# A change to a kernel

A Trainium2 kernel in raw Bass. Each change is traced through the code before it is run; then its result is given, and at the end why.

## The inputs

From the reference program:

~~~python
kernel_name = 'mk_macaron_d4_jaxref_r8_278f67'
~~~

The reference program's inputs, by name, type and shape:

~~~text
L0_attn_x: float32 [1, 2048, 128]
L0_attn_Wq: float32 [128, 1024]
L0_attn_Wk: float32 [128, 256]
L0_attn_Wv: float32 [128, 256]
L0_attn_Wconv: float32 [1536, 4]
L0_attn_Wa: float32 [128, 16]
L0_attn_Walpha: float32 [128, 16]
L0_attn_Wb: float32 [128, 4]
L0_attn_A_log: float32 [16]
L0_attn_dt_bias: float32 [16]
L0_attn_norm_w: float32 [64]
L0_attn_Wo: float32 [1024, 128]
L0_ffn_router_w: float32 [8, 128]
L0_ffn_router_b: float32 [8]
L0_ffn_expert_w: float32 [8, 128, 128]
L0_ffn_expert_b: float32 [8, 128]
L1_attn_W_in: float32 [128, 384]
L1_attn_b_in: float32 [384]
L1_attn_W_out: float32 [128, 128]
L1_attn_b_out: float32 [128]
L1_ffn_rw1: float32 [128, 128]
L1_ffn_rb1: float32 [128]
L1_ffn_rw2: float32 [128, 8]
L1_ffn_rb2: float32 [8]
L1_ffn_we1: float32 [8, 128, 512]
L1_ffn_be1: float32 [8, 512]
L1_ffn_we2: float32 [8, 512, 128]
L1_ffn_be2: float32 [8, 128]
L2_attn_guidance_trajectories: float32 [64, 128]
L2_ffn_router_gate: float32 [8, 128]
L2_ffn_w_gate: float32 [8, 512, 128]
L2_ffn_router_up: float32 [8, 128]
L2_ffn_w_up: float32 [8, 512, 128]
L2_ffn_router_down: float32 [8, 512]
L2_ffn_w_down: float32 [8, 128, 512]
L3_attn_a: float32 [128]
L3_attn_b: float32 [128]
L3_attn_w_out: float32 [128, 128]
L3_attn_b_out: float32 [128]
L3_ffn_router_w: float32 [128, 16]
L3_ffn_wg_r: float32 [16, 128, 32]
L3_ffn_wu_r: float32 [16, 128, 32]
L3_ffn_wd_r: float32 [16, 32, 128]
L3_ffn_wg_s: float32 [2, 128, 64]
L3_ffn_wu_s: float32 [2, 128, 64]
L3_ffn_wd_s: float32 [2, 64, 128]
~~~

## The kernel

This version passes the check below. Parts that the changes do not touch are left out, as marked.

~~~python
import numpy as np
import concourse.bass as bass
from concourse import mybir
from contextlib import ExitStack
F32 = mybir.dt.float32
BF16 = mybir.dt.bfloat16
ACT = mybir.ActivationFunctionType
ALU = mybir.AluOpType
AX = mybir.AxisListType
P = 128
D = 128
T = 2048
# ... lines 13 to 25 left out
        self.sem, self.start = sem, LEAD
    def at(self, n):
        return n + (self.start + 1)
class Later:
    def __init__(self, counter, by):
        self.counter, self.by, self.sem = counter, by, counter.sem
    def at(self, n):
        return self.counter.at(n + self.by)
# ... lines 34 to 72 left out
class Norm:
    def __init__(self, k, st, xn, ring=None, variance_bank=1, early=False, later=0, centre_bank=0, ln="ln", copied_later=0, apart=False):
        self.k, self.xn, self.ring, self.early, self.apart = k, xn, ring, early, apart
        self.bank0, self.bank1, self.ln = k.bank[centre_bank], k.bank[variance_bank], ln
        self.square, self.sd = st("ln_square", [P, TB]), st("ln_sd", [P, P])
        self.centred = Later(k.counter(ln + "_centred"), later)
        self.squared = Later(k.counter(ln + "_squared"), later)
        self.variance = Later(k.counter(ln + "_variance"), later)
        self.deviation = Later(k.counter(ln + "_deviation"), later)
        self.inverted = Later(k.counter(ln + "_inverted"), later)
        self.spread = Later(k.counter(ln + "_spread"), later)
        self.normed = Later(k.counter(ln + "_normed"), later)
        self.copied = Later(k.counter("ln_copied"), copied_later)
# ... lines 86 to 91 left out
    def pe_centre(self, pe, n):
        if self.apart:
            pass
        elif self.early:
            pe.wait_ge(self.copied.sem, self.copied.at(n - 1))
        else:
            pe.wait_ge(self.normed.sem, self.normed.at(n - 1))
        pe.matmul(self.bank0[:, :], self.k.centre[:, :], self.k.x[:, bass.ts(n, TB)],
                  start=True, stop=True).then_inc(self.centred.sem, 1)
    def act_square(self, act, n):
        act.wait_ge(self.centred.sem, self.centred.at(n))
        act.activation(self.square[:, :], self.bank0[:, :], ACT.Square).then_inc(self.squared.sem, 1)
        copy = act.activation(self.here(n), self.bank0[:, :], ACT.Copy)
        if self.early:
            copy.then_inc(self.copied.sem, 1)
    def pe_variance(self, pe, n):
        if self.early and not self.apart:
            pe.wait_ge(self.normed.sem, self.normed.at(n - 1))
        pe.wait_ge(self.squared.sem, self.squared.at(n))
        for j in range(TPB):
            mm = pe.matmul(self.bank1[32 * j:32 * j + 32, 0:P], self.k.mean[:, 0:32], self.square[:, j * P:(j + 1) * P],
                           start=True, stop=True)
        mm.then_inc(self.variance.sem, 1)
    def act_deviation(self, act, n):
        act.wait_ge(self.variance.sem, self.variance.at(n))
        act.activation(self.sd[:, :], self.bank1[:, 0:P], ACT.Sqrt,
                       bias=self.k.ln_eps[:, :]).then_inc(self.deviation.sem, 1)
    def dve_invert(self, dve, n):
        dve.wait_ge(self.deviation.sem, self.deviation.at(n))
        dve.reciprocal(self.sd[:, :], self.sd[:, :]).then_inc(self.inverted.sem, 1)
    def pe_spread(self, pe, n):
        pe.wait_ge(self.inverted.sem, self.inverted.at(n))
        for j in range(TPB):
            mm = pe.matmul(self.bank1[:, j * P:(j + 1) * P], self.k.ident[:, 32 * j:32 * j + 1].to_broadcast([P, P]),
                           self.sd[:, :], start=True, stop=True)
        mm.then_inc(self.spread.sem, 1)
    def dve_norm(self, dve, n, scale=None):
        dve.wait_ge(self.spread.sem, self.spread.at(n))
# ... lines 130 to 134 left out
        last.then_inc(self.normed.sem, 1)
class Route:
# ... lines 137 to 160 left out
        for i, (router, tokens) in enumerate(layers):
# ... lines 162 to 171 left out
    def pe_by_token(self, pe, n):
        pe.wait_ge(self.logits_out.sem, self.logits_out.at(n))
        pe.transpose(self.bank1[:, 0:P], self.logT[:, :], self.k.ident[:, :]).then_inc(self.by_token.sem, 1)
# ... lines 175 to 179 left out
    def dve_choose(self, dve, n, half=False):
# ... lines 181 to 184 left out
        dve.wait_ge(self.by_token.sem, self.by_token.at(n))
# ... lines 186 to 279 left out
class Dispatch:
# ... lines 281 to 296 left out
    def pe_by_token(self, pe, n):
        pe.wait_ge(self.logits_out.sem, self.logits_out.at(n))
        pe.transpose(self.bank1[:, 0:P], self.logT[:, :], self.k.ident[:, :]).then_inc(self.by_token.sem, 1)
# ... lines 300 to 302 left out
    def dve_first(self, dve, n):
# ... lines 304 to 306 left out
        dve.wait_ge(self.by_token.sem, self.by_token.at(n))
# ... lines 308 to 382 left out
    def act_tokens(self, act, n, bank):
        act.wait_ge(self.turned.sem, self.turned.at(n))
        act.activation(self.d.tokens[:, n % 2, :, :].rearrange("p j d -> p (j d)"), bank[:, :], ACT.Copy).then_inc(self.tokens_out.sem, 1)
    def pool_scatter(self, pool, n, first=0, end=2 * TPB):
# ... lines 387 to 390 left out
        for i in range(first, end):
            pool.indirect_dma_start(k.slot_rows[n % 2][:, :], bass.IndirectOffsetOnAxis(ap=d.row[:, n, i:i + 1], axis=0),
                                    d.tokens[:, n % 2, i % TPB, :], None).then_inc(self.put[n % 2].sem, 16)
class LinearDispatch:
# ... lines 395 to 416 left out
    def pe_by_token(self, pe, n):
        pe.wait_ge(self.logits_out.sem, self.logits_out.at(n))
        pe.transpose(self.bank1[:, 0:P], self.logT[:, :], self.k.ident[:, :]).then_inc(self.by_token.sem, 1)
    def dve_choose(self, dve, n):
# ... lines 421 to 424 left out
        dve.wait_ge(self.by_token.sem, self.by_token.at(n))
# ... lines 426 to 506 left out
        at = (i * TPB + j) * ROUTERS + r
        return bass.IndirectOffsetOnAxis(ap=self.d.row[:, n, at:at + 1], axis=0)
    def pool_scatter(self, pool, n, first=0, end=4 * TPB, when=None):
# ... lines 510 to 512 left out
        for step in range(first, end):
# ... lines 514 to 516 left out
            pool.indirect_dma_start(k.linear_rows[r][n % 2][:, :], self.row(n, r, i, j),
                                            k.desk.tokens[:, n % 2, j, :], None).then_inc(self.put[r][n % 2].sem, 16)
# ... lines 519 to 550 left out
        self.tokens = t("tokens", [P, 2, TPB, D])
class Leftover:
    def __init__(self, k, gather, mix, turn, add, added, passed):
        self.k, self.gather, self.mix, self.turn, self.add, self.added, self.passed = k, gather, mix, turn, add, added, passed
# ... lines 555 to 579 left out
class Ahead:
    def __init__(self, k, st, stage, w, loaded, xn=None, banks=(1,), later=NB, norm_later=NB, centre_bank=0, bank=1, copied_later=0,
                 apart=None, token_bank=0):
# ... lines 583 to 586 left out
        self.xn = k.xn if xn is None else xn
        self.token_bank = k.bank[token_bank]
        self.norm = Norm(k, st, self.xn, variance_bank=banks[0], later=norm_later, early=(stage in ("A1", "L1", "L2")),
                         centre_bank=centre_bank, copied_later=copied_later)
        self.second = Norm(k, st, self.xn, variance_bank=banks[1], later=norm_later, centre_bank=centre_bank if apart is None else apart,
                           early=(stage in ("L1", "L2")), copied_later=copied_later, apart=apart is not None) if len(banks) > 1 else None
# ... lines 593 to 603 left out
    def pe(self, pe, step, n=0):
        if step == "centre":
            self.norm.pe_centre(pe, n)
        elif step == "variance":
            self.norm.pe_variance(pe, n)
        elif step == "spread":
            self.norm.pe_spread(pe, n)
        elif self.route is None:
            return
        elif step == "hidden" and self.stage == "L1":
            pe.wait_ge(self.k.loaded, self.loaded)
            pe.wait_ge(self.norm.normed.sem, self.norm.normed.at(0))
            pe.matmul(self.k.bank[1][:, :], self.w["rw1"], self.xn[:, 0:TB], start=True, stop=True).then_inc(self.r_pre.sem, 1)
        elif step == "tokens":
            self.route.pe_tokens(pe, 0, self.token_bank, self.xn)
        elif step == "logits" and self.stage == "L1":
            pe.wait_ge(self.r_hid.sem, self.r_hid.at(0))
            self.route.pe_logits(pe, self.w["rw2"], lambda j: self.hidden[:, j * P:(j + 1) * P])
        elif step == "logits" and self.stage == "L2":
            pe.wait_ge(self.k.loaded, self.loaded)
            pe.wait_ge(self.norm.normed.sem, self.norm.normed.at(0))
            self.route.pe_logits(pe, self.w["router_gate_up"], lambda j: self.xn[:, j * P:(j + 1) * P])
        elif step == "logits":
            pe.wait_ge(self.k.loaded, self.loaded)
            pe.wait_ge(self.norm.normed.sem, self.norm.normed.at(0))
            self.route.pe_logits(pe, (self.w["router"], lambda j: self.xn[:, j * P:(j + 1) * P]))
        elif step == "by_token":
            self.route.pe_by_token(pe, 0)
        elif step == "turn" and self.stage in ("L1", "L2"):
            self.route.pe_rank(pe, 0)
        elif step == "turn":
            self.route.pe_turn_back(pe, 0)
    def act(self, act, step, n=0):
        if step == "square":
            self.norm.act_square(act, n)
        elif step == "deviation":
            self.norm.act_deviation(act, n)
        elif self.route is None:
            return
        elif step == "hidden" and self.stage == "L1":
            act.wait_ge(self.r_pre.sem, self.r_pre.at(0))
            act.activation(self.hidden[:, :], self.k.bank[1][:, :], ACT.Silu, bias=self.w["rb1"]).then_inc(self.r_hid.sem, 1)
        elif step == "tokens":
            self.route.act_tokens(act, 0, self.token_bank)
        elif step == "logits":
            self.route.act_logits_out(act, 0)
        elif step == "exp":
            self.route.act_exp(act, 0)
        elif step == "rows" and self.stage not in ("L1", "L2"):
            self.route.act_rows(act, 0, self.kept)
# ... lines 654 to 665 left out
    def dve(self, dve, step, n=0):
        if step == "invert":
            self.norm.dve_invert(dve, n)
        elif step == "norm":
            self.norm.dve_norm(dve, n, scale=self.scale)
        elif self.route is None:
            return
        elif step == "choose":
            self.route.dve_choose(dve, 0)
        elif step == "weigh":
            self.route.dve_weigh(dve, 0)
        elif step == "place" and self.stage in ("L1", "L2"):
            self.route.dve_place(dve, 0)
class Opening:
# ... lines 680 to 683 left out
    def pe_centre(self, pe, n):
        if n == 0:
            pe.wait_ge(self.here, 32)
        else:
            pe.wait_ge(self.x_here, 16)
# ... lines 689 to 699 left out
    def dve(self, dve):
        k, left = self.k, self.expert_b
        dve.wait_ge(self.weights_here, 16)
        for part in range(3):
            dve.tensor_copy(k.expert_b_parts[:, part, :], left)
            dve.drain()
            if part < 2:
                dve.tensor_tensor(self.bias_rest[:, :], left, k.expert_b_parts[:, part, :], ALU.subtract)
                dve.drain()
                left = self.bias_rest[:, :]
        dve.tensor_copy(k.ident_bf[:, :], k.ident)
        dve.wait_ge(self.select_here, 16)
        self.cast(dve, "selector8")
        dve.drain()
# ... lines 714 to 752 left out
def top1_ffn(k, w, loads=(), begun=False, follows=None, opening=None):
    nc, E = k.nc, 8
    with ExitStack() as s:
        st = lambda name, shape, dt=F32: s.enter_context(nc.sbuf_tensor(k.fresh(name), shape, dt))
        xn = k.xn
        rows = k.rows
        scaled = st("scaled", [P, 3, TB])
        norm = Norm(k, st, xn, variance_bank=5)
        route = Route(k, st, "route", E, 1, 1, "all", rows, bias=w["router_b"])
        spread, scale, used = (k.counter(x) for x in ("spread", "scaled", "expert_used"))
# ... lines 763 to 768 left out
        ahead = follows(k, st, later=NB, banks=(5,)) if follows else None
# ... lines 770 to 778 left out
        def _(pe):
            def logits(n):
                pe.wait_ge(norm.normed.sem, norm.normed.at(n))
# ... lines 782 to 800 left out
            def put_weights(m):
# ... lines 802 to 806 left out
                pe.matmul(spread_to[m % 3], k.selector[E][:, e, :], rows[:, n * TB:(n + 1) * TB],
                          start=True, stop=True).then_inc(spread.sem, 1)
# ... lines 809 to 829 left out
            def route_after(step):
                ahead.pe(pe, {0: 'hidden', 1: 'logits', 2: 'by_token', 5: 'turn'}.get(step))
                if ahead.route:
                    ahead.pe(pe, {1: 'centre', 3: 'variance', 6: 'spread'}.get(step), 1)
                    if step == 4:
                        pe.wait_ge(ahead.norm.copied.sem, ahead.norm.copied.at(1))
# ... lines 836 to 875 left out
        def _(dve):
# ... lines 877 to 886 left out
            def scale_input(m):
                n = m // E
                dve.wait_ge(spread.sem, spread.at(m))
# ... lines 890 to 919 left out
def sorted_silu_ffn(k, w, loads=(), begun=None, follows=None, leave=False):
    nc, C = k.nc, 4
    TILES, RING, LAST, AHEAD = SLOT_TILES, 6, NB * SLOT_TILES - 1, 2
    HIDDEN = (0, 3, 4)
    with ExitStack() as s:
        st = lambda name, shape, dt=F32: s.enter_context(nc.sbuf_tensor(k.fresh(name), shape, dt))
        xn, d = k.xn, k.desk
# ... lines 927 to 929 left out
        hidden = st("hidden", [P, len(HIDDEN), C, P])
# ... lines 931 to 933 left out
        norm = Norm(k, st, xn, early=True, centre_bank=5)
# ... lines 935 to 947 left out
        ahead = follows(k, st, later=NB, centre_bank=5, copied_later=NB, token_bank=5) if follows else None
# ... lines 949 to 1053 left out
        def _(pe):
            def turn_tokens(n):
                pe.wait_ge(norm.normed.sem, norm.normed.at(n))
                route.pe_tokens(pe, n, k.bank[5], xn)
            def prepare(n, step):
# ... lines 1059 to 1066 left out
                elif step == "hidden":
                    pe.wait_ge(norm.normed.sem, norm.normed.at(n))
# ... lines 1069 to 1120 left out
            for n in range(NB):
                for m in range(TILES):
# ... lines 1123 to 1135 left out
                    if m == (3 if (early or linear) and n == NB - 1 else 6) and n > 1:
                        if early and n == NB - 1:
                            pe.wait_ge(ahead.norm.copied.sem, ahead.norm.copied.at(0))
# ... lines 1139 to 1141 left out
                    elif m == 13 and n == NB - 1:
                        if ahead:
                            pe.wait_ge(ahead.norm.copied.sem, ahead.norm.copied.at(1))
# ... lines 1145 to 1164 left out
            if not leave:
                if early:
                    pe.wait_ge(ahead.norm.copied.sem, ahead.norm.copied.at(2))
# ... lines 1168 to 1309 left out
def sorted_linear_ffn(k, w, loads=(), begun=None, follows=None, left=None):
# ... lines 1311 to 1315 left out
    with ExitStack() as s:
        st = lambda name, shape, dt=F32: s.enter_context(nc.sbuf_tensor(k.fresh(name), shape, dt))
        xn, d = k.xn, k.linear_desk
# ... lines 1319 to 1322 left out
        norm = Norm(k, st, xn, early=True, apart=True)
# ... lines 1324 to 1335 left out
        ahead = follows(k, st, later=0, banks=(7, 1), centre_bank=6, bank=7) if follows else None
# ... lines 1337 to 1436 left out
        def _(pe):
# ... lines 1438 to 1499 left out
            def route_block(n, step):
                if n == NB:
                    return
                if step == 0:
                    pe.wait_ge(norm.normed.sem, norm.normed.at(n))
# ... lines 1505 to 1507 left out
                elif step == 2:
                    if n > 1:
                        pe.wait_ge(norm.copied.sem, norm.copied.at(n))
# ... lines 1511 to 1529 left out
            def host(m):
                step = {5: "centre", 8: "variance", 11: "spread", 15: "logits", 17: "by_token", 24: "turn"}.get(m)
                if step:
                    ahead.pe(pe, step)
                if m == 14:
                    ahead.second.pe_centre(pe, 1)
                elif m == 16:
                    pe.wait_ge(down_route.shifted.sem, down_route.shifted.at(1))
                    ahead.second.pe_variance(pe, 1)
                elif m == 19:
                    ahead.second.pe_spread(pe, 1)
# ... lines 1541 to 1560 left out
            def down_logits(n):
                if n == NB - 2 and ahead:
                    pe.wait_ge(ahead.second.normed.sem, ahead.second.normed.at(1))
# ... lines 1564 to 1611 left out
        def _(act):
# ... lines 1613 to 1655 left out
            def host(m):
                step = {5: "square", 8: "deviation", 15: "logits", 19: "exp", 24: "rows"}.get(m)
                if step:
                    ahead.act(act, step)
                if m == 14:
                    ahead.second.act_square(act, 1)
                elif m == 16:
                    ahead.second.act_deviation(act, 1)
# ... lines 1664 to 1697 left out
        def _(dve):
# ... lines 1699 to 1753 left out
            def host(m):
                step = {9: "invert", 12: "norm", 18: "choose", 20: "weigh"}.get(m)
                if step:
                    ahead.dve(dve, step)
                if m == 17:
                    ahead.second.dve_invert(dve, 1)
                elif m == 22:
                    ahead.second.dve_norm(dve, 1)
# ... lines 1762 to 1806 left out
def shared_routed_ffn(k, w, loads=(), begun=None, follows=None):
    nc, C = k.nc, 4
    C1 = C + 1
    with ExitStack() as s:
        st = lambda name, shape, dt=F32: s.enter_context(nc.sbuf_tensor(k.fresh(name), shape, dt))
        local = Carve(k.wide_tiles)
        xn = k.xn
        gated = local("gated", [P, 3, TB])
        gate_weighted = local("gate_weighted", [P, 2, TB])
        hidden = local("hidden", [P, 2, TB])
        norm = Norm(k, st, xn, variance_bank=7)
# ... lines 1818 to 1826 left out
        ahead = follows(k, st, later=0, banks=(7,)) if follows else None
# ... lines 1828 to 1834 left out
        def normed(i, step):
# ... lines 1836 to 1847 left out
        def _(pe):
            def logits(n):
                pe.wait_ge(norm.normed.sem, norm.normed.at(n))
# ... lines 1851 to 1896 left out
        def _(act):
# ... lines 1898 to 1903 left out
            for i in range(CHUNKS):
# ... lines 1905 to 1909 left out
                if normed(i, 0):
                    norm.act_square(act, normed(i, 0))
                if routed(i, 0):
                    route.act_exp(act, routed(i, 0))
                if normed(i, 1):
                    norm.act_deviation(act, normed(i, 1))
# ... lines 1916 to 1918 left out
                if ahead and n == NB - 2:
                    ahead.act(act, ("square", "deviation", None, "square", "deviation")[c], c // 3)
                elif ahead and n == NB - 1:
                    ahead.act(act, (None, "square", "deviation", None, None)[c], 2)
# ... lines 1923 to 1936 left out
        def _(dve):
            def hide(i):
# ... lines 1939 to 1946 left out
                dve.tensor_tensor(hidden[:, i % 2, :], gates, up_to[i % 2], ALU.mult).then_inc(inter_ready.sem, 1)
# ... lines 1948 to 1951 left out
            for i in range(CHUNKS):
# ... lines 1953 to 1962 left out
                if normed(i, 2):
                    norm.dve_invert(dve, normed(i, 2))
                if normed(i, 3):
                    norm.dve_norm(dve, normed(i, 3))
                if ahead and n == NB - 2:
                    ahead.dve(dve, (None, "invert", "norm", None, "invert")[c], c // 3)
                elif ahead and n == NB - 1:
                    ahead.dve(dve, ("norm", None, "invert", "norm", None)[c], 1 if c == 0 else 2)
# ... lines 1971 to 1973 left out
    k.passed({"spread": 64 * NB, "scaled": NB * C, "gate_ready": CHUNKS, "up_ready": CHUNKS, "gate_silu": CHUNKS,
              "inter_ready": CHUNKS, "expert_used": CHUNKS, "x_done": NB})
def scan_attention(k, w, follows):
    nc = k.nc
    with ExitStack() as s:
# ... lines 1979 to 1982 left out
        norm = Norm(k, st, driven, variance_bank=5)
# ... lines 1984 to 1986 left out
        ahead = follows(k, st, later=0, banks=(7, 7), centre_bank=3)
# ... lines 1988 to 1991 left out
        def _(pe):
# ... lines 1993 to 1997 left out
            norm.pe_centre(pe, 3)
            project(0)
            norm.pe_variance(pe, 3)
            project(1)
            norm.pe_spread(pe, 3)
            pe.wait_ge(x_done.sem, x_done.at(0))
            ahead.pe(pe, "centre")
            project(2)
            ahead.pe(pe, "variance")
            ahead.pe(pe, "spread")
            project(3)
            ahead.pe(pe, "logits")
            ahead.pe(pe, "by_token")
            ahead.second.pe_centre(pe, 1)
            ahead.second.pe_variance(pe, 1)
            ahead.second.pe_spread(pe, 1)
            ahead.pe(pe, "turn")
        @block.scalar
        def _(act):
# ... lines 2017 to 2020 left out
            ahead.act(act, "square")
            ahead.act(act, "deviation")
# ... lines 2023 to 2025 left out
            ahead.act(act, "exp")
            ahead.act(act, "rows")
        @block.vector
        def _(dve):
# ... lines 2030 to 2049 left out
            ahead.dve(dve, "invert")
# ... lines 2051 to 2053 left out
            ahead.dve(dve, "choose")
            ahead.second.dve_invert(dve, 1)
            ahead.dve(dve, "weigh")
# ... lines 2057 to 2059 left out
def window_attention(k, w, follows=None):
    nc, G, NT = k.nc, 64, T // P
    V = P + G
    with ExitStack() as s:
        st = Carve(k.big_upper)
        xn = st("xn", [P, NT, V])
# ... lines 2066 to 2068 left out
        var, rstd, mag_sq, mag, floor, inv, along, weight, blend, total = (columns(x) for x in (
            "variance", "rstd", "mag_square", "mag", "mag_floor", "mag_inverse", "dot_scale", "own_scale", "guide_scale", "total"))
# ... lines 2071 to 2081 left out
        (guide_sized, guide_united, guide_turn, guide_ready, centred, projected, deviation, xn_ready, diffed, mag_ready,
# ... lines 2083 to 2085 left out
        ahead = follows(k, junk_st, later=0, norm_later=0, banks=(7, 7), centre_bank=6, bank=7, token_bank=6)
# ... lines 2087 to 2089 left out
        def two_banks(b, at=0):
# ... lines 2091 to 2096 left out
        def _(pe):
            def centre(b):
                pe.wait_ge(xn_ready.sem, xn_ready.at(b - 2))
                for t in range(TPB):
                    mm = pe.matmul(two_banks(b)[:, t, 0:P], k.x[:, tile(b, t) * P:(tile(b, t) + 1) * P], k.centre[:, :],
                                   start=True, stop=True)
                mm.then_inc(centred.sem, 1)
            def project(b):
                if b == 0:
                    pe.wait_ge(guide_ready.sem, guide_ready.at(0))
                pe.wait_ge(deviation.sem, deviation.at(b))
# ... lines 2108 to 2131 left out
            def turn(b):
# ... lines 2133 to 2146 left out
            centre(0)
            centre(1)
# ... lines 2149 to 2152 left out
            for b in range(NB):
                if b + 2 < NB:
                    centre(b + 2)
# ... lines 2156 to 2161 left out
            turn(0)
            window_sums(2)
            add_up(0)
            turn(1)
            pe.wait_ge(done.sem, done.at(0))
            ahead.pe(pe, "centre")
            window_sums(3)
            ahead.pe(pe, "variance")
            add_up(1)
            turn(2)
            ahead.pe(pe, "spread")
            add_up(2)
            ahead.pe(pe, "logits")
            ahead.pe(pe, "tokens")
            turn(3)
            ahead.pe(pe, "by_token")
            add_up(3)
            pe.wait_ge(ahead.route.tokens_out.sem, ahead.route.tokens_out.at(0))
            ahead.second.pe_centre(pe, 1)
            ahead.pe(pe, "turn")
            pe.wait_ge(ahead.route.placed.sem, ahead.route.placed.at(0))
            ahead.second.pe_variance(pe, 1)
            ahead.second.pe_spread(pe, 1)
        @block.scalar
        def _(act):
# ... lines 2187 to 2189 left out
            def deviate(b):
# ... lines 2191 to 2195 left out
                act.activation(of(rstd, b), of(var, b), ACT.Sqrt, scale=1.0 / D, bias=k.ln_eps[:, :]).then_inc(deviation.sem, 1)
# ... lines 2197 to 2234 left out
            ahead.act(act, "square")
            ahead.act(act, "deviation")
# ... lines 2237 to 2239 left out
            ahead.act(act, "tokens")
            guide_out(3)
            ahead.act(act, "exp")
# ... lines 2243 to 2245 left out
        def _(dve):
# ... lines 2247 to 2258 left out
            def normalise(b):
                dve.wait_ge(deviation.sem, deviation.at(b))
# ... lines 2261 to 2324 left out
            ahead.dve(dve, "invert")
# ... lines 2326 to 2328 left out
            ahead.dve(dve, "choose")
            add_to_x(3)
            ahead.dve(dve, "weigh")
            ahead.dve(dve, "place")
# ... lines 2333 to 2336 left out
def softmax_attention(k, w, scratch, follows=None):
    nc = k.nc
    HEADS, HD, GH = 16, 8, 4
    GROUPS, KT, QB = HEADS // GH, T // P, NB
    STEPS = GROUPS * QB
    SCALE = HD ** -0.5
    TILES_OF = KT * GH
    PAIRS_OF = 2 * GH * TPB
    AHEAD = PAIRS_OF + 8
    BEGUN, MORE_AT = PAIRS_OF + 3, (1, 4, 7, 10, 12)
# ... lines 2347 to 2356 left out
    with ExitStack() as s:
        st = lambda name, shape, dt=F32: s.enter_context(nc.sbuf_tensor(k.fresh(name), shape, dt))
        xn = k.xn[:, :]
        q_ops = k.big_low[:, 0:8192].bitcast(BF16).rearrange("p (b q h t) -> p b q h t", b=2, q=QB, h=GH)
        group_cols = KT * GH * 32
# ... lines 2362 to 2369 left out
        norm = Norm(k, early, xn, early=True)
# ... lines 2371 to 2386 left out
        names = ("qk_pre", "qk_out", "qk_split", "v_pre", "v_out", "v_ready",
                 "max_loaded", "row_scores", "row_max", "max_split", "max_turned", "max_out", "scores", "exponentials",
# ... lines 2389 to 2391 left out
        (pre, out, split, v_pre, v_out, v_ready, max_loaded, row_scores, row_max, max_split,
# ... lines 2393 to 2397 left out
        def pair_at(m):
            i, hp = m // PAIRS_OF, m % 2
            return (i, hp, m // 2 % 4, m // 8) if i == 0 else (i, hp, m % PAIRS_OF // 8, m // 2 % 4)
        def pairs_before(i, kt):
            if i == 0:
                return BEGUN + 2 * kt + sum(1 for at in MORE_AT if at < kt)
            return min(AHEAD + PAIRS_OF * i + 2 * kt, PAIRS_OF * STEPS)
        def last_pair_before(i, kt):
            return pairs_before(i, kt) - 1
        def item_bank(kind, n, j):
            return k.bank[2 + ITEMS.index((kind, n, j)) % 4]
        TURN_AT, PROJECT_AT, LAST = 13, 10, (STEPS - 1) % 2
        FIRST_PROJECTED = STEPS - QB
# ... lines 2411 to 2413 left out
        def ring_at(i, m):
            return i * RING_OF + m + (1 if m >= TURN_SLOT and i + 1 < STEPS else 0)
        def ring_bank(at):
            return k.bank[2 + at % 3]
        def wait_ring(eng, at):
# ... lines 2419 to 2422 left out
            if slot == TURN_SLOT and i + 1 < STEPS:
                eng.wait_ge(max_out.sem, max_out.at(i + 1))
            else:
                eng.wait_ge(expd.sem, expd.at(i * TILES_OF + slot - (1 if slot > TURN_SLOT and i + 1 < STEPS else 0)))
        ahead = follows(k, Carve(k.big_low[:, 0:8 * TB]), later=0, banks=(1, 6), apart=6, token_bank=0, copied_later=NB) if follows else None
# ... lines 2428 to 2433 left out
        with nc.Block() as block:
            @block.sync
            def _(sp):
# ... lines 2437 to 2448 left out
                def load_row_keys(g):
                    if g > 1:
                        sp.wait_ge(row_scores.sem, row_scores.at(PAIRS_OF * (g - 1) * QB - 1))
# ... lines 2452 to 2517 left out
                for i in range(STEPS):
# ... lines 2519 to 2523 left out
                    if i + 1 < STEPS:
# ... lines 2525 to 2532 left out
            def _(pool):
# ... lines 2534 to 2555 left out
                def values(g):
                    if g > 1:
                        pool.wait_ge(summed.sem, summed.at((g - 1) * QB * KT - 1))
                    bias = w["v_bias"][:, g * 32:(g + 1) * 32].rearrange("p (h d) -> p h d", d=HD)
                    for half in range(2):
                        at = slice(half * KT // 2, (half + 1) * KT // 2)
                        last = pool.tensor_tensor(v_group[g % 2][:, at, :, 0:HD],
                                                  v_all[half][:, :, g * 32:(g + 1) * 32].rearrange("p t (h d) -> p t h d", d=HD),
                                                  bias.unsqueeze(1).to_broadcast([P, KT // 2, GH, HD]), ALU.add)
# ... lines 2565 to 2592 left out
                for i in range(STEPS):
# ... lines 2594 to 2597 left out
                    if i + 1 < STEPS:
# ... lines 2599 to 2602 left out
            def _(pe):
                def item(kind, n, j):
# ... lines 2605 to 2613 left out
                    pe.wait_ge(norm.normed.sem, norm.normed.at(n))
                    into = item_bank(kind, n, j)
                    tokens = xn[:, n * TB:(n + 1) * TB]
                    if kind == "row":
                        pe.matmul(into[:, :], w["row_q" if j else "row_k"], tokens, start=True, stop=True).then_inc(row_pre.sem, 1)
                    elif kind == "qk":
                        pe.matmul(into[:, :], w["qk"][:, j, :], tokens, start=True, stop=True).then_inc(pre.sem, 1)
# ... lines 2621 to 2625 left out
                def row_pair(m):
                    i, hp, qt, kb = pair_at(m)
                    g = i // QB
                    if m == 0:
                        pe.wait_ge(norm.normed.sem, norm.normed.at(NB - 1))
                    if m < PAIRS_OF and m % 8 == 0:
                        pe.wait_ge(row_made.sem, row_made.at(max(ROW_ITEMS.index((kb, 0)), 1)))
                    elif m == PAIRS_OF:
                        pe.wait_ge(row_made.sem, row_made.at(2 * NB - 1))
                    elif m % (PAIRS_OF * QB) == 0:
                        pe.wait_ge(rows_loaded[g % 2].sem, dma(rows_loaded[g % 2], ROW_OPERANDS * ((g + 1) // 2)))
                    if m > 1:
                        pe.wait_ge(row_max.sem, row_max.at(m - 2))
# ... lines 2639 to 2644 left out
                def turn_max(i):
                    pe.wait_ge(max_split.sem, max_split.at(i))
                    if i == 0:
                        pe.wait_ge(row_max.sem, row_max.at(PAIRS_OF - 1))
# ... lines 2649 to 2655 left out
                def score(i, m):
                    g, kt, h = i // QB, m // GH, m % GH
# ... lines 2658 to 2666 left out
                    pe.matmul(ring_bank(ring_at(i, m))[:, :], k_ops[:, g % 2, h, kt * P:(kt + 1) * P],
                              q_ops[:, g % 2, i % QB, h, :], start=True, stop=True).then_inc(scores.sem, 1)
                def sum_values(i, kt):
                    g = i // QB
                    pe.wait_ge(expd.sem, expd.at(i * TILES_OF + (kt * GH + GH - 1)))
                    if kt == 0:
                        pe.wait_ge(sums_out.sem, sums_out.at(i - 1))
                        pe.wait_ge(v_ready.sem, v_ready.at(g))
                    for h in range(GH):
                        mm = pe.matmul(k.bank[5][32 * h:32 * h + 32, :], v_group[g % 2][:, kt, h, :],
                                       probs[:, kt % 2, h, :], start=(kt == 0), stop=(kt == KT - 1))
                    mm.then_inc(summed.sem, 1)
                def turn_last():
                    pe.wait_ge(sums_out.sem, sums_out.at(STEPS - 1))
# ... lines 2681 to 2683 left out
                    pe.wait_ge(inverted.sem, inverted.at(STEPS - 1))
                    for j in range(TPB):
                        mm = pe.transpose(k.bank[3][:, j * P:(j + 1) * P], by_sum[:, j * P:(j + 1) * P], k.ident[:, :])
                    mm.then_inc(max_turned.sem, 1)
                def project(i, before):
                    qb = i % QB
                    pe.wait_ge(packed.sem, dma(packed, GH * (i + 1)))
                    pe.wait_ge(row_max.sem, row_max.at(before))
                    pe.matmul(k.bank[7][:, :], w["out"][:, 0:D], attn[:, qb * TB:(qb + 1) * TB],
                              start=True, stop=True).then_inc(y_ready.sem, 1)
                def project_last():
                    others = (GROUPS - 1) * GH * HD
                    pe.wait_ge(packed.sem, dma(packed, GH * (STEPS - 1)))
                    pe.wait_ge(x_done.sem, x_done.at(QB - 2))
                    pe.matmul(k.bank[7][:, :], w["out"][0:others, 0:D], attn[0:others, (QB - 1) * TB:T], start=True, stop=False)
# ... lines 2699 to 2704 stand in the diff
                norm.pe_variance(pe, NB - 1)
                item("qk", 0, 0)
                item("qk", 0, 1)
                norm.pe_spread(pe, NB - 1)
                for m in range(PAIRS_OF):
                    row_pair(m)
                    if m in ITEM_AT:
                        item(*ITEM_AT[m])
                turn_max(0)
                for m in range(PAIRS_OF, BEGUN):
                    if m == PAIRS_OF + 1:
                        pe.wait_ge(max_out.sem, max_out.at(0))
                    row_pair(m)
                for i in range(STEPS):
                    for m in range(TILES_OF):
                        kt, h = m // GH, m % GH
                        score(i, m)
                        pair, pair_end = pairs_before(i, kt), pairs_before(i, kt + 1)
                        more = pair < PAIRS_OF * STEPS
                        if h == 2:
                            if kt == PROJECT_AT + 1 and more and i > FIRST_PROJECTED:
                                pe.wait_ge(x_done.sem, x_done.at(i - 1 - FIRST_PROJECTED))
                                row_pair(pair - 1)
                            if i > 0 or kt > 0:
# ... lines 2729 to 2748 stand in the diff
                            row_pair(pair)
                        if kt == PROJECT_AT and i > FIRST_PROJECTED:
                            project(i - 1, last_pair_before(i, kt))
                        elif more:
                            for later in range(pair + 1, pair_end):
                                row_pair(later)
                sum_values(STEPS - 1, KT - 1)
                project_last()
            @block.scalar
            def _(act):
                def item(kind, n, j):
# ... lines 2760 to 2786 left out
                def exponential(i, m):
                    kt, h = m // GH, m % GH
                    act.wait_ge(scores.sem, scores.at(i * TILES_OF + m))
                    if h == 0 and (i > 0 or kt > 1):
                        act.wait_ge(summed.sem, summed.at(i * KT + kt - 2))
                    act.activation(probs[:, kt % 2, h, :], ring_bank(ring_at(i, m))[:, :], ACT.Exp, scale=SCALE).then_inc(expd.sem, 1)
                def copy_sums(i):
                    act.wait_ge(summed.sem, summed.at(i * KT + (KT - 1)))
# ... lines 2795 to 2797 left out
                norm.act_square(act, NB - 1)
                item("row", 0, 0)
                item("row", 0, 1)
                norm.act_deviation(act, NB - 1)
                for of in ITEMS[2:]:
                    item(*of)
                max_rows_out(0)
                for i in range(STEPS):
                    for m in range(TILES_OF):
                        exponential(i, m)
                        if m == 2 and i > 0:
# ... lines 2809 to 2822 stand in the diff
            @block.vector
            def _(dve):
                def row_operand(n, j):
                    rows, less = row_of[j]
                    at = ROW_ITEMS.index((n, j))
                    dve.wait_ge(row_out.sem, row_out.at(at))
                    dve.scalar_tensor_tensor(rows[:, n * TB:(n + 1) * TB], row_high[at % 3][:, :], w["row_less"][:, less:less + 1],
                                             row_whole[at % 3], ALU.mult, ALU.add).then_inc(row_made.sem, 1)
                def row_highest(m):
                    i, hp, qt, kb = pair_at(m)
                    dve.wait_ge(row_scores.sem, row_scores.at(m))
                    into = highest[:, i % 2, :, kb:kb + 1].rearrange("p (h q) o -> p h (q o)", q=TPB)[:, 2 * hp:2 * hp + 2, qt:qt + 1]
                    dve.tensor_reduce(into, k.row_pair[hp].rearrange("p (h t) -> p h t", h=2), AX.X, ALU.max).then_inc(row_max.sem, 1)
                    if m % PAIRS_OF == PAIRS_OF - 1:
# ... lines 2837 to 2840 left out
                def invert(i):
                    dve.wait_ge(sums_dealt.sem, dma(sums_dealt, i + 1))
                    dve.reciprocal(inverse[:, :], inverse[:, :]).then_inc(inverted.sem, 1)
                def divide_last():
                    dve.wait_ge(max_turned.sem, max_turned.at(STEPS))
                    by_token = k.bank[2][:, :].rearrange("p (a m) -> p a m", m=32)
                    dve.reciprocal(inverse[:, :].unsqueeze(2), by_token[:, :, HD:HD + 1])
                    dve.drain()
                    dve.tensor_tensor(by_sum[:, :].rearrange("p (a m) -> p a m", m=32), by_token,
# ... lines 2850 to 2858 left out
                for m in range(BEGUN):
                    row_highest(m)
                    if m in KEYS_AT:
                        row_operand(KEYS_AT[m], 0)
                    if m == PAIRS_OF - 1:
                        for n in range(1, NB):
                            row_operand(n, 1)
                for i in range(STEPS):
                    for kt in range(KT):
                        pair, pair_end = pairs_before(i, kt), pairs_before(i, kt + 1)
                        if kt == 4 and i > 0:
# ... lines 2870 to 2880 stand in the diff
                        for later in range(pair + 1, pair_end):
                            row_highest(later)
                divide_last()
                add_to_x(QB - 1)
    for name, n in (*((f"qk_kept_{b}", NB // 2 * STORES) for b in range(2)),
                    ("queries_loaded", 9), ("operands_loaded_0", FIRST_OPERANDS + OPERANDS), ("operands_loaded_1", GROUPS // 2 * OPERANDS),
                    ("rows_loaded_0", ROW_OPERANDS), ("rows_loaded_1", GROUPS // 2 * ROW_OPERANDS), ("max_loaded", STEPS), ("sums_dealt", STEPS - 1), ("inverse_kept", STEPS - 1), ("inverse_back", GH * (STEPS - 1)),
                    ("sums_packed", GH * (STEPS - 1))):
        k.counters[name].start += 16 * n
    norm.passed()
    k.passed({"qk_pre": 2 * NB, "qk_out": 2 * NB, "qk_split": 2 * NB, "v_pre": NB, "v_out": NB, "v_ready": GROUPS,
              "row_scores": STEPS * PAIRS_OF, "row_max": STEPS * PAIRS_OF, "max_split": STEPS, "max_turned": STEPS + 2,
              "max_out": STEPS, "scores": STEPS * TILES_OF, "exponentials": STEPS * TILES_OF, "summed": STEPS * KT,
              "sums_out": STEPS + 1, "sums_inverted": STEPS, "normalised": STEPS - 1, "y_ready": QB, "x_done": QB,
              "ones_made": 2, "neg_made": STEPS, "row_pre": 2 * NB, "row_out": 2 * NB, "row_made": 2 * NB})
# ... lines 2896 to 3033 left out
def project_and_convolve(k, w, scratch, gates, tiles):
# ... lines 3035 to 3038 left out
    norm = Norm(k, st, None, ring=[xn[:, 3:] for xn in ring])
# ... lines 3040 to 3048 left out
    made, copied, haloed, convolved, taps_ready = (
# ... lines 3050 to 3058 left out
    with nc.Block() as block:
        @block.tensor
        def _(pe):
# ... lines 3062 to 3069 left out
            def block_of(n, nxt, prev):
                xn = ring[n % 2]
                pe.wait_ge(norm.normed.sem, norm.normed.at(n))
                for j in range(TILES):
                    if j % 3 < 2:
                        pe.wait_ge(copied.sem, copied.at(item(n, j) - 2))
# ... lines 3076 to 3086 left out
                    if j == 1 and nxt:
                        norm.pe_centre(pe, n + 1)
                    if j == 1 and prev:
                        key_sums(n - 1)
                    if j == 4 and nxt:
                        norm.pe_variance(pe, n + 1)
                    if j == 9 and nxt:
                        norm.pe_spread(pe, n + 1)
# ... lines 3095 to 3104 left out
        def _(act):
            def copy(n, j):
# ... lines 3107 to 3113 left out
                act.activation(acc[:, s, :], banks[s][:, :], ACT.Copy,
                               scale=w["conv"][:, 4 * j + 3:4 * j + 4]).then_inc(copied.sem, 1)
# ... lines 3116 to 3146 left out
        def _(pool):
# ... lines 3148 to 3151 left out
            def block_of(n, nxt, prev):
                for j in range(TILES):
# ... lines 3154 to 3156 left out
                    pool.wait_ge(copied.sem, copied.at(item(n, j)))
# ... lines 3158 to 3228 left out
def run_chunks(k, w, tables, tiles, follows):
# ... lines 3230 to 3255 left out
    with ExitStack() as s:
        local = lambda name, shape, dt=F32: s.enter_context(nc.sbuf_tensor(k.fresh(name), shape, dt))
        ahead = follows(k, local, later=0, norm_later=0, banks=(7, 1), centre_bank=6, bank=4)
        ahead.second.bank0 = k.bank[0]
# ... lines 3260 to 3281 left out
        def _(pe):
# ... lines 3283 to 3363 left out
            def chunk(c, b, nxt, prev):
                product(c, b, 0)
                pe.wait_ge(o_out.sem, o_out.at(c * 2 - 1))
                if not nxt:
                    ahead.pe(pe, "centre")
# ... lines 3369 to 3375 left out
                else:
                    ahead.pe(pe, "variance")
                product(c, b, 1)
                if not nxt:
                    ahead.pe(pe, "spread")
                    pe.wait_ge(ahead.norm.normed.sem, ahead.norm.normed.at(0))
# ... lines 3382 to 3393 left out
                if not nxt:
                    ahead.pe(pe, "by_token")
# ... lines 3396 to 3405 left out
            def epilogue():
                pe.wait_ge(oT_ready.sem, oT_ready.at(NCH * 2 - 3))
                ahead.second.pe_centre(pe, 1)
                ahead.second.pe_variance(pe, 1)
                pe.wait_ge(ahead.route.shifted.sem, ahead.route.shifted.at(0))
                turn_o(NCH - 1, False)
                ahead.second.pe_spread(pe, 1)
                project(NCH - 1)
                ahead.pe(pe, "turn")
            each_chunk(pe, prologue, chunk, epilogue)
        @block.scalar
        def _(act):
# ... lines 3418 to 3445 left out
            def deviation(c):
# ... lines 3447 to 3454 left out
            def chunk(c, b, nxt, prev):
                if nxt:
                    copy_gates(c + 1, 1 - b)
                else:
                    ahead.act(act, "square")
# ... lines 3460 to 3463 left out
                if prev:
                    squares(c - 1)
                    if not nxt:
                        ahead.act(act, "deviation")
# ... lines 3468 to 3473 left out
            def epilogue():
                ahead.second.act_square(act, 1)
                deviation(NCH - 1)
                ahead.second.act_deviation(act, 1)
                ahead.act(act, "exp")
# ... lines 3479 to 3530 left out
        def _(dve):
# ... lines 3532 to 3573 left out
            def variance(c):
# ... lines 3575 to 3599 left out
            def chunk(c, b, nxt, prev):
# ... lines 3601 to 3603 left out
                else:
                    ahead.dve(dve, "invert")
# ... lines 3606 to 3625 left out
                else:
                    ahead.dve(dve, "choose")
# ... lines 3628 to 3632 left out
            def epilogue():
                variance(NCH - 1)
                factor_of_o(NCH - 1)
                ahead.second.dve_invert(dve, 1)
                ahead.dve(dve, "weigh")
# ... lines 3638 to 3649 left out
ROUTE_STEPS = ("logits", "logits_out", "by_token", "shifted", "exped", "weighed", "turned", "rows")
COUNTERS = (
    ["ln_centred", "ln_copied", "ln_squared", "ln_variance", "ln_deviation", "ln_inverted", "ln_spread", "ln_normed"]
    + [f"{r}_{x}" for r in ("route", "down_route", "wide_route") for x in ROUTE_STEPS]
    + ["rows_kept", "spread", "scaled", "expert_used", "y_ready", "x_done", "router_pre", "router_hidden",
       "hidden_pre", "hidden_done", "gate_ready", "up_ready", "gate_silu", "inter_ready", "scan_input", "scanned", "win_guide_size", "win_guide_unit", "win_guide_turned", "win_guide_ready",
       "win_values", "win_summed", "win_scaled", "win_mixed", "win_guided", "win_guided_out", "win_out", "win_done", "qk_pre", "qk_out", "qk_split", "qk_kept_0", "qk_kept_1", "operands_loaded_0", "operands_loaded_1", "rows_loaded_0", "rows_loaded_1",
       "max_loaded", "sums_dealt", "sums_inverted", "inverse_back",
            "row_scores", "row_max", "max_split", "max_turned", "max_out", "scores", "exponentials", "summed",
            "sums_out", "normalised", "v_pre", "v_out", "v_ready", "ones_made", "inverse_kept", "neg_made", "row_pre", "row_out", "row_made", "queries_loaded", "sums_packed"]
    + ["gka_" + x for x in (
        "made", "copied", "convolved", "kept_0", "kept_1", "kept_2", "kept_3", "silu", "k_squared", "haloed", "taps_ready",
# ... lines 3662 to 3666 left out
EITHER = dict(zip(
    ["route_weighed", "route_turned", "route_rows"] + ["gka_" + x for x in (
        "made", "copied", "convolved", "silu", "k_squared", "haloed", "taps_ready", "z_made", "z_out", "loaded", "steps_here", "since_here",
# ... lines 3670 to 3672 left out
EITHER.update(zip(["gka_" + x for x in ("state_decayed", "state_made", "state", "o_var", "o_sd", "o_factor", "o_scaled", "o_turned", "oT", "y")],
                  ["win_" + x for x in ("centred", "projected", "deviation", "xn", "diffed", "mag", "parts", "dot_scale", "weight", "exp")]))
# ... lines 3675 to 3711 left out
            "before": np.triu(np.full((P, P), 1 / P, f), 1), "tile_no": np.tile(np.arange(16, dtype=f)[None], (P, 1)),
# ... lines 3713 to 3792 left out
    where, at = {}, 0
# ... lines 3794 to 3821 left out
        second = k.sbuf("w_gates_or_A1_or_A2", [P, max(NCH * GATES, width["A1"], width["A2"])])
        resident.update(A0=first[:, 0:width["A0"]], L3=first[:, 0:width["L3"]],
                        A3=first[:, width["L3"]:width["L3"] + width["A3"]],
                        A1=second[:, 0:width["A1"]], A2=second[:, 0:width["A2"]])
# ... lines 3826 to 3843 left out
        k.xn = k.sbuf("xn", [P, T])
        k.centre, k.mean, k.ident, k.ln_eps, k.before, k.tile_no = (
            piece("const", n) for n in ("centre", "mean", "ident", "ln_eps", "before", "tile_no"))
# ... lines 3847 to 3980 left out
~~~

## The check

Each version is built for the chip and then run in the instruction-level simulator with its race detector on. The run must end, and the outputs must be finite and agree with the reference within bounds. A version can fail by a data race, a semaphore race, a deadlock, NaN or inf, wrong values, a read of memory that it has not written, or a refusal by the build. The simulator fills memory that was never written with NaN and refuses most reads of bytes that still belong to an earlier tile. The race detector takes semaphore waits and drains, with what follows from them, as order. Queue order serves between TensorE's matmuls and transposes, except in the row-tile case below; on another engine it does not order a compute instruction's write after an earlier compute instruction's read, whatever the distance. It also counts as data races, when nothing orders them, two engines on one PSUM bank and 32-partition quadrant, reads included; two matmuls from different row tiles of one tiling mode into one bank and quadrant; and two Pool instructions in which different Q7 cores both read or both write the same 16 partitions, the cores being counted from each operand's start partition. A wait on an engine's compute instruction covers its earlier compute instructions. Most reads of SBUF or PSUM bytes last written under another tensor's name are refused, padding included.

## Change 1, to the kernel above

~~~diff
--- before.py
+++ after.py
@@ -2699,6 +2699,18 @@
                     turn_last()
                     pe.wait_ge(sums_out.sem, sums_out.at(STEPS))
                     pe.matmul(k.bank[7][:, :], w["out"][:, D:2 * D], sums[:, LAST, :], start=False, stop=True).then_inc(y_ready.sem, 1)
+                def host(t):
+                    if t == 13:
+                        pe.wait_ge(row_max.sem, row_max.at(PAIRS_OF * STEPS - 1))
+                    ahead.pe(pe, {13: "centre", 15: "variance", 18: "spread", 20: "tokens", 21: "hidden", 23: "logits", 24: "by_token",
+                                  26: "turn"}.get(t))
+                    if t == 14:
+                        ahead.second.pe_centre(pe, 1)
+                    elif t == 15:
+                        pe.wait_ge(ahead.norm.copied.sem, ahead.norm.copied.at(1))
+                        ahead.second.pe_variance(pe, 1)
+                    elif t == 19:
+                        ahead.second.pe_spread(pe, 1)
                 norm.pe_centre(pe, NB - 1)
                 item("row", 0, 0)
                 item("row", 0, 1)
@@ -2729,20 +2741,8 @@
                                 sum_values(i if kt > 0 else i - 1, (kt - 1) % KT)
                         if h < GH - 1:
                             continue
-                        if i == STEPS - 1 and ahead:
-                            if kt == 0:
-                                pe.wait_ge(row_max.sem, row_max.at(PAIRS_OF * STEPS - 1))
-                            ahead.pe(pe, {0: "centre", 2: "variance", 4: "spread", 5: "hidden", 7: "logits", 8: "by_token",
-                                          10: "turn"}.get(kt))
-                            if kt == 0:
-                                ahead.second.pe_centre(pe, 1)
-                            elif kt == 2:
-                                pe.wait_ge(ahead.norm.copied.sem, ahead.norm.copied.at(1))
-                                ahead.second.pe_variance(pe, 1)
-                            elif kt == 4:
-                                ahead.second.pe_spread(pe, 1)
-                            elif kt == 5:
-                                ahead.pe(pe, "tokens")
+                        if ahead:
+                            host((i - STEPS + 2) * KT + kt)
                         if kt == TURN_AT and i + 1 < STEPS:
                             turn_max(i + 1)
                         if more:
@@ -2809,14 +2809,13 @@
                             copy_sums(i - 1)
                         if m == TURN_AT * GH + 3 and i + 1 < STEPS:
                             max_rows_out(i + 1)
-                        if i == STEPS - 1 and ahead and m % GH == GH - 1:
-                            ahead.act(act, {0: "square", 2: "deviation", 5: "hidden", 7: "logits", 9: "exp"}.get(m // GH))
-                            if m // GH == 0:
+                        if ahead and m % GH == GH - 1:
+                            t = (i - STEPS + 2) * KT + m // GH
+                            ahead.act(act, {13: "square", 16: "deviation", 21: "tokens", 22: "hidden", 23: "logits", 25: "exp"}.get(t))
+                            if t == 14:
                                 ahead.second.act_square(act, 1)
-                            elif m // GH == 2:
+                            elif t == 16:
                                 ahead.second.act_deviation(act, 1)
-                            elif m // GH == 5:
-                                ahead.act(act, "tokens")
                 copy_sums(STEPS - 1)
                 act.wait_ge(max_turned.sem, max_turned.at(STEPS + 1))
                 act.activation(sums[:, LAST, :], k.bank[3][:, :], ACT.Copy).then_inc(sums_out.sem, 1)
@@ -2870,11 +2869,12 @@
                             invert(i - 1)
                         if pair < PAIRS_OF * STEPS:
                             row_highest(pair)
-                        if i == STEPS - 1 and ahead:
-                            ahead.dve(dve, {3: "invert", 4: "norm", 8: "choose", 10: "weigh", 11: "place"}.get(kt))
-                            if kt == 3:
+                        if ahead:
+                            t = (i - STEPS + 2) * KT + kt
+                            ahead.dve(dve, {17: "invert", 18: "norm", 24: "choose", 26: "weigh", 27: "place"}.get(t))
+                            if t == 17:
                                 ahead.second.dve_invert(dve, 1)
-                            elif kt == 4:
+                            elif t == 19:
                                 ahead.second.dve_norm(dve, 1)
                         if kt == PROJECT_AT and i > FIRST_PROJECTED:
                             add_to_x(i - 1 - FIRST_PROJECTED)
~~~

### Trace

1. The diff, hunk by hunk.
 - PE, new `host(t)`: `t = (i - STEPS + 2) * KT + kt`. It holds centre 13, second centre 14, variance and second variance 15, spread 18, second spread 19, tokens 20, hidden 21, logits 23, by_token 24, turn 26. It touches PSUM banks 0, 1 and 6, `xn`, and the `ln_*` semaphores.
 - PE, main loop: the old block, gated on `i == STEPS - 1`, is replaced by the call of `host`.
 - ACT: square 13, second square 14, both deviations 16, tokens 21, hidden 22, logits 23, exp 25.
 - DVE: both inverts 17, norm 18, second norm 19, choose 24, weigh 26, place 27.

2. Numbers. T = 2048, TB = 512 and NB = 4 give KT = 16 and QB = 4. GROUPS = 4, STEPS = 16, PAIRS_OF = 32 and AHEAD = 40. For i = 13, t runs from -16 to -1, and no key matches. For i = 14, t is 0..15; for i = 15 it is 16..31. So t = 13 is (14, 13), t = 18 is (15, 2), t = 20 is (15, 4) and t = 27 is (15, 11). Each `.get` that misses returns None, and the `ahead` methods do nothing for it.

3. Can the wait at t = 13, `row_max.at(PAIRS_OF * STEPS - 1)`, pair 511, hang? `pairs_before(14, kt)` = 40 + 448 + 2kt, so kt = 11 gives 510 and kt = 12 gives 512. At (14, 10) `project` takes the place of the `later` pair. At (14, 11) PE issues `row_pair(pair - 1)` = 509, then 510 and 511. DVE reduces 510 and 511 in its own kt = 11. All pairs are issued before t = 13, so the wait can be met. `turn_max(15)` follows the host call and waits on the split of those same rows.

4. Is block 1 of x final when `second.pe_centre(pe, 1)` reads it at t = 14? `project(13)` runs at (14, 10). At (14, 11) `more` holds (510 < 512) and i > 12, so PE executes `pe.wait_ge(x_done.sem, x_done.at(i - 1 - FIRST_PROJECTED))`, which is `x_done.at(1)`. Blocks 0 and 1 have been added by then.

5. Do the ahead buffers land on live operands now that they start in i = 14? They come from `Carve(k.big_low[:, 0:8 * TB])`, fp32 columns 0..4095. `q_ops` is 16384 bf16 values in 8192 fp32 columns, so its half b = 0 is exactly those columns. `score` reads `q_ops[:, g % 2, ...]`; for i = 12..15, g = 3 and the half is b = 1. Half 0 was last read for i = 11. ACT writes the square after `centred`, a later PE instruction, so those reads are covered. The printed part of the change adds no load into half 0.

6. Banks. First norm: centre in bank 0, variance and spread in bank 1. Second: all in bank 6. Scores use banks 2 to 4, value sums bank 5, projections bank 7. The row pairs' banks are not printed, but the wait at t = 13 covers every reduction of them by DVE. The second variance overwrites bank 6 at t = 15 after `pe.wait_ge(ahead.norm.copied.sem, ahead.norm.copied.at(1))`, and ACT's copy at t = 14 is its last read of the centred values. The bank 0 reads by ACT at t = 13 precede that same copy, so a later PE write to bank 0 is ordered behind them.

7. Circular waits? ACT squares at 13 and 14; PE needs them at 15. PE variance at 15 feeds ACT at 16, and DVE inverts at 17 feed PE at 18 and 19. DVE norms at 18 and 19 need PE's spreads of 18 and 19. Each host step comes after its producer's step, and the exponentials up to ACT's step need only scores that PE has already issued. No cycle appears.

8. Waits that went with the removed block. Old order at kt = 5: `ahead.pe(... 5: "hidden" ...)` first, then `elif kt == 5: ahead.pe(pe, "tokens")`. The L1 "hidden" branch executes `pe.wait_ge(self.norm.normed.sem, self.norm.normed.at(0))`, so PE stood behind DVE's norm of block 0 before the token transposes. Now "tokens" is at t = 20 and "hidden" at t = 21, so that wait comes after the transposes.

9. Does the "tokens" step wait itself? Its branch is `self.route.pe_tokens(pe, 0, self.token_bank, self.xn)`, with no wait. The body of `pe_tokens` is left out. Its arguments carry no norm, and `turn_tokens` puts `pe.wait_ge(norm.normed.sem, norm.normed.at(n))` in front of the same call. In `window_attention`, "tokens" follows "logits", whose L2 branch waits on `normed`. The printed callers supply this order.

10. Is the order supplied some other way between DVE's norm (t = 18) and PE's tokens (t = 20)?
 - PE's last DVE-side wait is the second spread at t = 19, `pe.wait_ge(self.inverted.sem, self.inverted.at(n))` with n = 1.
 - DVE's order is invert(0), invert(1) at t = 17, norm(0) at 18, norm(1) at 19. `inverted.at(1)` covers only work up to the second invert, so neither norm.
 - PE's scores wait on `expd`, from ACT. ACT's printed waits at t = 16..20 are on `scores`, `summed` and `variance`, all from PE. `copy_sums(14)` falls at m = 2 of i = 15, kt = 0, before the norm; its left-out lines follow only older work.
 - The row pairs, whose `row_max` wait tied PE to DVE, ended at (14, 11). `project(14)` with its `packed` wait comes at kt = 10, t = 26.
 No printed line orders `normed(0)` before the transposes.

11. What is then read: ACT's copy puts centred values in `xn` block 0 at t = 13 (`self.here(n)`), DVE's `dve_norm` scales them into block 0 at t = 18, and PE transposes that block at t = 20. The ACT copy is ordered by `copied.at(1)`; the DVE write against the PE read is not. The engines run in parallel and synchronise only through semaphores, as the architecture page of the Trainium skill says. DVE may well be done in practice, since its input came from PE's t = 18 spread, but timing gives no order to the race detector. If PE came first, the tokens would be centred but unscaled.

12. Remaining places. Hidden at t = 21 writes bank 1, which DVE's norm reads; the `normed.at(0)` wait precedes it. ACT hidden at 22, logits at 23 and DVE choose at 24 keep their producer order. ACT tokens at 21 waits `turned`. New operands and shapes are unchanged, so the build has nothing new to refuse, and SBUF space does not grow.

13. Weighing. The early start, the x blocks, the overlay and the banks hold. The one fault is the swap of "tokens" before "hidden", which leaves the read of `xn` block 0 unordered with DVE's write on every schedule. A wait hidden inside `pe_tokens` would save it, and `turn_tokens` speaks against one. The forecast is a data race between DVE's norm and PE's token transposes.

Verdict before the run: it fails with a data race (chance of passing: 13 in 100).

### Result

The version failed with a data race.

~~~text
RaceCondition: Single-core race (core 0)
READ(xn) without proper synchronization with prior op WRITE(xn) which is DVE instruction #1640, but this READ is only synchronized with DVE instructions through #1639.
Prior Instruction I-18580 : DVE TensorTensor wait:S[ln_spread]>=25 out=[dt.float32@xn_set:[[2048, 128], [1, 512]]] in=[dt.float32@psum_set+512:[[4096, 128], [1, 512]], dt.float32@xn_set:[[2048, 128], [1, 512]]] op=AluOpType.mult  update:S[ln_normed]++1
Current Instruction I-14764 :  PE Matmult out=[dt.float32@psum_set:[[4096, 128], [1, 128]]] in=[dt.float32@w_const_set+256:[[553, 128], [1, 128]], dt.float32@xn_set:[[2048, 128], [1, 128]]] start_tensor_calc=True stop_tensor_calc=True is_transpose=True tile_size=(128, 128) tile_position=(0, 0) 
~~~

## Trying a fix

Steps 8 to 11 found it. DVE #1640 multiplies `xn` block 0 with bank 1 (`psum_set+512`), while the PE transpose is ordered only through DVE #1639. The repair must supply `normed.at(0)` before "tokens"; a wait at t = 20 keeps the new schedule and leaves unchanged the other callers, whose order already holds.

~~~diff
--- before.py
+++ after.py
@@ -2703,4 +2703,6 @@
                     if t == 13:
                         pe.wait_ge(row_max.sem, row_max.at(PAIRS_OF * STEPS - 1))
+                    elif t == 20:
+                        pe.wait_ge(ahead.norm.normed.sem, ahead.norm.normed.at(0))
                     ahead.pe(pe, {13: "centre", 15: "variance", 18: "spread", 20: "tokens", 21: "hidden", 23: "logits", 24: "by_token",
                                   26: "turn"}.get(t))
~~~

The wait covers DVE's write of block 0 before the first transpose. It cannot close a cycle: DVE's norm at t = 18 needs only the spread that PE issued at t = 18. The later wait in "hidden" becomes redundant and no count moves. The remaining risk is a second race that this one hid, in the left-out bodies of the route or in the second norm's bank 6, but the printed orders there look sound. Chance of passing: 88 in 100.

The patched version passed the check.

The run confirms that the wait at t = 20 removes the race and that no second one shows in the simulator; the patched version was not run on a chip. The patch cures the fault and keeps every moved step, giving up only the overlap that raced. No other printed place needs mending. "needs only the spread" is too narrow: in DVE's queue that norm also stands behind both inverts, which wait on `deviation`, and lines 130 to 134 of its body are left out.

## Why change 1 failed

The rule that decides is that a wait on an engine's compute instruction covers that instruction and its earlier compute instructions, never a later one; the engines synchronise only through semaphores, as the Trainium skill's architecture page says. Before the change the transposes were protected by the `normed.at(0)` wait of the L1 "hidden" step, which came first at kt = 5. On a chip PE could transpose centred but unscaled tokens if it came first; how often was not measured.

The trace in hindsight. The forecast was right. Steps 8 to 10 decided it. Step 7 has a false clause: "Each host step comes after its producer's step". Square 13 shares its t with centre 13, second square 14 with second centre 14, and norms 18 and 19 with spreads 18 and 19; the waits still form no cycle. Its "need only scores" is too narrow as well: the first exponential of a key tile also waits on `summed`, for value sums that PE issued one key tile earlier, so no cycle comes from it either.

Step 9 rested on the left-out body of `pe_tokens`; the message shows that no sufficient wait hides there. Step 11 took block 0 as the target of the left-out `here`; the norm's `xn_set` input fits that. The patched version's pass leaves the doubts of steps 3 to 7 and 12 without a fault that the check sees.

To carry over. When steps of a hosted schedule are moved or reordered, list the semaphore waits that each step carries, and check that a step without its own wait still follows one that covers the last write to what it reads and the last reads and writes of what it overwrites; a wait on the same engine's earlier instruction (here the invert) does not cover the later one.
